# A change to a kernel

A Trainium2 kernel in raw Bass. Each change is traced through the code before it is run; then its result is given, and at the end why.

## The inputs

From the reference program:

~~~python
kernel_name = 'mk_xattn_seq_d1_seqx_r2_07db13'
_drawn_inputs = setup_inputs
def setup_inputs(seed: int=0):
    np.random.seed(seed)
    _w = jnp.asarray
    def _rec_inputs():
        import jax
        import jax.numpy as jnp
        _rk = jax.random.key(seed)
        x = -7.109e-05 + 0.9999 * jax.random.normal(jax.random.fold_in(_rk, 1), (8, 224, 512), jnp.float32)
        _lenS = 224 - jax.random.randint(jax.random.fold_in(_rk, 7), (8,), 0, max(1, 224 // 4) + 1, jnp.int32)
        _lenS2 = 750 - jax.random.randint(jax.random.fold_in(_rk, 8), (8,), 0, max(1, 750 // 4) + 1, jnp.int32)
        _ctx_1024P = jax.random.normal(jax.random.fold_in(_rk, 11), (8, 16, 512), jnp.float32)
        _ctx_1024c = jax.random.dirichlet(jax.random.fold_in(_rk, 511), 0.3 * jnp.ones((16,), jnp.float32), (8, 750))
        _ctx_1024t = jnp.einsum('bsk,bkd->bsd', _ctx_1024c, _ctx_1024P)
        _ctx_1024t = _ctx_1024t * jax.lax.rsqrt(jnp.mean(jnp.square(_ctx_1024t)) + 1e-12) * 0.953939
        ctx_1024 = -5.72187e-05 + 0.999849 * (_ctx_1024t + 0.3 * jax.random.normal(jax.random.fold_in(_rk, 611), (8, 750, 512), jnp.float32))
        return (x, ctx_1024)
    x, ctx_1024 = _rec_inputs()
    def _L0_xattn_setup():
        import jax, jax.numpy as jnp
        import numpy as np
        TOPK = 10
        NUM_HEADS = 16
        key = jax.random.key(seed)
        ks = jax.random.split(key, 8)
        B, N, S, D = (32, 1024, 1024, 512)
        sc = 1.0 / np.sqrt(D)
        return {'base_hidden': jax.random.normal(ks[0], (B, N, D), jnp.float32), 'scaffold_hidden': jax.random.normal(ks[1], (B, S, D), jnp.float32), 'in_proj_w': jax.random.normal(ks[2], (3 * D, D), jnp.float32) * sc, 'in_proj_b': jax.random.normal(ks[3], (3 * D,), jnp.float32) * 0.02, 'out_w': jax.random.normal(ks[4], (D, D), jnp.float32) * sc, 'out_b': jax.random.normal(ks[5], (D,), jnp.float32) * 0.02, 'score_w': jax.random.normal(ks[6], (1, D), jnp.float32) * sc, 'score_b': jax.random.normal(ks[7], (1,), jnp.float32) * 0.02}
    _L0_xattn_all = _L0_xattn_setup()
    _L0_xattn_in = {k: v for k, v in _L0_xattn_all.items() if k in ('in_proj_w', 'in_proj_b', 'out_w', 'out_b', 'score_w', 'score_b')}
    del _L0_xattn_all
    return {'x': x, 'ctx_1024': ctx_1024, 'L0_xattn_in_proj_w': _L0_xattn_in['in_proj_w'], 'L0_xattn_in_proj_b': _L0_xattn_in['in_proj_b'], 'L0_xattn_out_w': _L0_xattn_in['out_w'], 'L0_xattn_out_b': _L0_xattn_in['out_b'], 'L0_xattn_score_w': _L0_xattn_in['score_w'], 'L0_xattn_score_b': _L0_xattn_in['score_b']}
def setup_inputs(seed=0):
    import zlib
    import numpy as np
    out = dict(_drawn_inputs(seed))
    spreads = {}
    factors = {'L0_xattn_in_proj_b': 8.0, 'L0_xattn_out_b': 8.0}
    for name, (base, spread) in spreads.items():
        noise = np.random.default_rng([zlib.crc32(name.encode()), seed]).standard_normal(out[name].shape)
        drawn = base * np.exp(spread * noise) if base else spread * noise
        out[name] = jnp.asarray(drawn.astype(out[name].dtype))
    for name, factor in factors.items():
        out[name] = (out[name] * factor).astype(out[name].dtype)
    return out
~~~

## The kernel

This version passes the check below.

~~~python
from contextlib import ExitStack
import concourse.bass as bass
from concourse import mybir
F32 = mybir.dt.float32
I32 = mybir.dt.int32
U32 = mybir.dt.uint32
ALU = mybir.AluOpType
ACT = mybir.ActivationFunctionType
AX = mybir.AxisListType
RMAX = bass.bass_isa.ReduceOp.max
B, N, D, S = 8, 224, 512, 750
HEADS, TOPK = 16, 10
DH = D // HEADS
P = 128
DT = D // P
HPT = P // DH
S_T = 6
S_P = S // S_T
BANK_T = S_T // 2
X_P = N // 2
HQ = HEADS * TOPK
GROUPS = [(0, 2), (2, B)]
GB = max(b1 - b0 for b0, b1 in GROUPS)
BQ = B * TOPK
SCALE = float(DH) ** -0.5
LOWEST = -3.4028234663852886e38
QK_STEPS = DT + 1
QK_UNITS = 2 * QK_STEPS
WARM_SCORES, WARM_CHOICE, WARM_GATHER = 12, 10, 12
CTX_MAIN = 120
def build(nc, x, ctx_rows, ctx_cols, wq, wk, wv, wo, in_bias, out_b, score_w, score_b, out):
    x_rows = x.rearrange("b n d -> (b n) d")
    out_rows = out.rearrange("b n d -> (b n) d")
    x_pairs = x.rearrange("b (p j) d -> p b j d", j=2)
    out_pairs = out.rearrange("b (p j) d -> p b j d", j=2)
    stack = ExitStack()
    with stack:
        def sb(name, shape, dt=F32):
            return stack.enter_context(nc.sbuf_tensor(name, shape, dt))
        def ps(name, shape):
            return stack.enter_context(nc.psum_tensor(name, shape, F32))
        def sem(name):
            return stack.enter_context(nc.semaphore(name))
        x_sb = sb("x_sb", [X_P, B, 2, D])
        wq_sb = sb("wq_sb", [P, DT, D])
        wk_sb = sb("wk_sb", [P, DT, D])
        wv_sb = sb("wv_sb", [P, DT, D])
        wo_sb = sb("wo_sb", [P, DT, D])
        bias_sb = sb("bias_sb", [P, 3, DT])
        out_b_sb = sb("out_b_sb", [BQ, D])
        score_w_sb = sb("score_w_sb", [X_P, D])
        score_b_sb = sb("score_b_sb", [GB, 1])
        ctx_c = [sb(f"ctx_c{n}", [P, DT, S_T, S_P]) for n in range(2)]
        ctx_r = [sb(f"ctx_r{n}", [S_P, S_T, D]) for n in range(2)]
        ident = sb("ident", [P, P])
        ones = sb("ones", [P, P])
        own_batch = sb("own_batch", [GB, GB, TOPK])
        row_base_i = sb("row_base_i", [GB, len(GROUPS)], I32)
        row_base = sb("row_base", [GB, len(GROUPS)])
        products = [sb(f"product{j}", [X_P, D]) for j in range(2)]
        scores = sb("scores", [X_P, 2, B])
        score_rows = sb("score_rows", [GB, N])
        score_rest = sb("score_rest", [GB, N])
        top = sb("top", [GB, 16])
        top_idx = sb("top_idx", [GB, 16], U32)
        idx_diag = sb("idx_diag", [GB, len(GROUPS), BQ])
        row_idx = [sb(f"row_idx{g}", [b1 * TOPK, 1], U32) for g, (b0, b1) in enumerate(GROUPS)]
        picked = [sb(f"picked{g}", [b1 * TOPK, D]) for g, (b0, b1) in enumerate(GROUPS)]
        picked_T = [sb(f"picked_T{g}", [P, DT, b1 * TOPK]) for g, (b0, b1) in enumerate(GROUPS)]
        key_bias = sb("key_bias", [P, DT, P])
        q_diag = [sb(f"q_diag{g}", [P, DT, b1 - b0, HPT, TOPK])
                  for g, (b0, b1) in enumerate(GROUPS)]
        qk = sb("qk", [P, B, QK_STEPS, HQ])
        col_max = sb("col_max", [S_P, HQ])
        all_max = sb("all_max", [S_P, HQ])
        shift = sb("shift", [S_P, HQ])
        probs = [sb(f"probs{n}", [S_P, S_T, HQ]) for n in range(2)]
        prob_sum = [sb(f"prob_sum{n}", [S_P, HQ]) for n in range(2)]
        inv_sum = sb("inv_sum", [P, HQ])
        mix = sb("mix", [P, DT, HEADS, BQ])
        o_T = sb("o_T", [P, DT, BQ])
        y_sb = sb("y_sb", [BQ, D])
        logits_ps = [ps(f"logits_ps{n}", [P, 2, 512]) for n in range(2)]
        mix_ps = [ps(f"mix_ps{n}", [P, 512]) for n in range(2)]
        misc_ps = [ps(f"misc_ps{n}", [P, 512]) for n in range(2)]
        x_in = [sem(f"x_in{b}") for b in range(B)]
        score_w_in, score_b_in, bias_in, out_b_in = sem("score_w_in"), sem("score_b_in"), sem("bias_in"), sem("out_b_in")
        wq_in, wk_in, wv_in, wo_in = sem("wq_in"), sem("wk_in"), sem("wv_in"), sem("wo_in")
        ctx_c_in = [sem(f"ctx_c_in{n}") for n in range(2)]
        ctx_r_in = [sem(f"ctx_r_in{n}") for n in range(2)]
        consts_cleared, consts_done, vec_consts = sem("consts_cleared"), sem("consts_done"), sem("vec_consts")
        scored, scores_T, topk_step = sem("scored"), sem("scores_T"), sem("topk_step")
        idx_diag_done, idx_moved, idx_ready = sem("idx_diag_done"), sem("idx_moved"), sem("idx_ready")
        gathered = [sem(f"gathered{g}") for g in range(len(GROUPS))]
        picked_T_ps, picked_T_done = sem("picked_T_ps"), sem("picked_T_done")
        q_ps, q_done = sem("q_ps"), sem("q_done")
        qk_ps, qk_done = sem("qk_ps"), sem("qk_done")
        logits_done, max_done, max_step, shift_done = sem("logits_done"), sem("max_done"), sem("max_step"), sem("shift_done")
        shifted, exp_done, sum_done, den_done = sem("shifted"), sem("exp_done"), sem("sum_done"), sem("den_done")
        inv_done = sem("inv_done")
        mix_ready = [sem(f"mix_ready{n}") for n in range(2)]
        mix_out = [sem(f"mix_out{n}") for n in range(2)]
        o_ps, o_done, y_ps, y_done = sem("o_ps"), sem("o_done"), sem("y_ps"), sem("y_done")
        x_copied, scattered = sem("x_copied"), sem("scattered")
        block = stack.enter_context(nc.Block())
        @block.sync
        def _(sp):
            def load_cols(b, n):
                sp.dma_start(ctx_c[n][:, :, :, :], ctx_cols[b, :, :, :, :]).then_inc(ctx_c_in[n], 16)
            def load_rows(b, n):
                sp.dma_start(ctx_r[n][0:CTX_MAIN, :, :], ctx_rows[b, 0:CTX_MAIN, :, :]).then_inc(ctx_r_in[n], 16)
                sp.dma_start(ctx_r[n][CTX_MAIN:S_P, :, :], ctx_rows[b, CTX_MAIN:S_P, :, :]).then_inc(ctx_r_in[n], 16)
            def load_x(b0, b1):
                for b in range(b0, b1):
                    sp.dma_start(x_sb[:, b, :, :], x_pairs[:, b, :, :]).then_inc(x_in[b], 16)
            def copy_x(b):
                sp.dma_start(out_pairs[:, b, :, :], x_sb[:, b, :, :]).then_inc(x_copied, 16)
            load_x(*GROUPS[0])
            sp.dma_start(wq_sb[:, :, :], wq).then_inc(wq_in, 16)
            sp.dma_start(wk_sb[:, :, :], wk).then_inc(wk_in, 16)
            load_x(GROUPS[1][0], GROUPS[1][0] + 2)
            sp.wait_ge(gathered[0], 16)
            load_cols(0, 0)
            load_cols(1, 1)
            load_x(GROUPS[1][0] + 2, B)
            load_rows(0, 0)
            sp.wait_ge(gathered[1], 16)
            load_rows(1, 1)
            for b in range(B):
                sp.wait_ge(x_in[b], 16)
            with sp.Fori(0, B // 2 - 1) as i:
                for n in range(2):
                    b = i * 2 + (2 + n)
                    sp.wait_ge(logits_done, i * 2 + (1 + n))
                    load_cols(b, n)
                    sp.wait_ge(mix_ready[1], i * 2 + (1 + n))
                    load_rows(b, n)
                    copy_x(i * 2 + n)
            copy_x(B - 2)
            copy_x(B - 1)
            sp.dma_start(wv_sb[:, :, :], wv).then_inc(wv_in, 16)
            sp.dma_start(wo_sb[:, :, :], wo).then_inc(wo_in, 16)
            sp.wait_ge(scattered, 16)
        @block.gpsimd
        def _(pool):
            pool.memset(ident[:, :], 0.0).then_inc(consts_cleared, 1)
            pool.memset(own_batch[:, :, :], 0.0).then_inc(consts_cleared, 1)
            pool.memset(idx_diag[:, :, :], 0.0).then_inc(consts_done, 1)
            pool.wait_ge(consts_cleared, 2)
            pool.affine_select(out=ident[:, :], in_=ident[:, :], compare_op=ALU.not_equal, fill=1.0,
                               base=0, pattern=[[-1, P]], channel_multiplier=1).then_inc(consts_done, 1)
            pool.affine_select(out=own_batch[:, :, :], in_=own_batch[:, :, :], compare_op=ALU.not_equal, fill=1.0,
                               base=0, pattern=[[-1, GB], [0, TOPK]], channel_multiplier=1).then_inc(consts_done, 1)
            pool.iota(row_base_i[:, :], pattern=[[GROUPS[1][0] * N, len(GROUPS)]], base=0, channel_multiplier=N)\
                .then_inc(consts_done, 1)
            def gather(g):
                pool.wait_ge(idx_ready, g + 1)
                pool.indirect_dma_start(out=picked[g][:, :], out_offset=None, in_=x_rows,
                                        in_offset=bass.IndirectOffsetOnAxis(ap=row_idx[g][:, 0:1], axis=0))\
                    .then_inc(gathered[g], 16)
            gather(0)
            for b in range(B):
                if b in (GROUPS[0][0], GROUPS[1][0]):
                    pool.wait_ge(qk_done, QK_UNITS if b < GROUPS[1][0] else 2 * QK_UNITS)
                pool.wait_ge(max_done, b + 1)
                pool.wait_ge(shifted, b)
                pool.tensor_tensor(col_max[:, :], col_max[:, :], qk[0:S_P, b, DT, :], ALU.add).then_inc(max_step, 1)
                pool.wait_ge(max_step, b * 2 + 1)
                pool.partition_all_reduce(all_max[:, :], col_max[:, :], S_P, RMAX).then_inc(max_step, 1)
                pool.wait_ge(max_step, b * 2 + 2)
                pool.tensor_tensor(shift[:, :], qk[0:S_P, b, DT, :], all_max[:, :], ALU.subtract).then_inc(shift_done, 1)
                if b == 0:
                    gather(1)
            pool.wait_ge(x_copied, 16 * B)
            pool.wait_ge(y_done, 1)
            pool.indirect_dma_start(out=out_rows, out_offset=bass.IndirectOffsetOnAxis(ap=row_idx[1][:, 0:1], axis=0),
                                    in_=y_sb[:, :], in_offset=None).then_inc(scattered, 16)
        @block.scalar
        def _(act):
            act.dma_start(score_w_sb[:, :], score_w.broadcast_to([X_P, D])).then_inc(score_w_in, 16)
            act.dma_start(score_b_sb[:, :], score_b.broadcast_to([GB, 1])).then_inc(score_b_in, 16)
            act.dma_start(bias_sb[:, :, :], in_bias).then_inc(bias_in, 16)
            def copy_queries(g):
                b0, b1 = GROUPS[g]
                act.wait_ge(picked_T_ps, g + 1)
                nc.scalar.activation(picked_T[g][:, :, :], misc_ps[1][:, 0:DT * b1 * TOPK]
                                     .rearrange("p (t q) -> p t q", t=DT), ACT.Copy).then_inc(picked_T_done, 1)
                for u in range(QK_UNITS):
                    step, half = u // 2, u % 2
                    act.wait_ge(qk_ps, g * QK_UNITS + u + 1)
                    nc.scalar.activation(
                        qk[:, b0:b1, step, half * (HQ // 2):(half + 1) * (HQ // 2)].rearrange("p b (e c) -> p e b c", e=2),
                        misc_ps[u % 2][:, 0:HQ // 2 * (b1 - b0)].rearrange("p (e b c) -> p e b c", e=2, b=b1 - b0),
                        ACT.Copy).then_inc(qk_done, 1)
            def exponential(b, n):
                act.wait_ge(shifted, b + 1)
                nc.scalar.activation(probs[n][:, :, :], probs[n][:, :, :], ACT.Exp, scale=SCALE).then_inc(exp_done, 1)
            copy_queries(0)
            act.dma_start(out_b_sb[:, :], out_b.broadcast_to([BQ, D])).then_inc(out_b_in, 16)
            exponential(0, 0)
            exponential(1, 1)
            copy_queries(1)
            with act.Fori(1, B // 2) as i:
                exponential(i * 2, 0)
                exponential(i * 2 + 1, 1)
        @block.vector
        def _(dve):
            def score(b):
                dve.wait_ge(x_in[b], 16)
                for j in range(2):
                    if b:
                        dve.wait_ge(scored, 2 * b + j - 1)
                    nc.vector.tensor_tensor_reduce(
                        out=products[j][:, :], in0=x_sb[:, b, j, :], in1=score_w_sb[:, :], scale=1.0, scalar=0.0,
                        op0=ALU.mult, op1=ALU.add, accum_out=scores[:, j, b:b + 1]).then_inc(scored, 1)
            def choose(g):
                b0, b1 = GROUPS[g]
                nb = b1 - b0
                steps = [0]
                def link(ins):
                    steps[0] += 1
                    ins.then_inc(topk_step, 1)
                    dve.wait_ge(topk_step, 6 * g + steps[0])
                dve.wait_ge(scores_T, g + 1)
                link(nc.vector.tensor_scalar(
                    score_rows[0:nb, :].rearrange("b (p j) -> b j p", j=2),
                    logits_ps[0][0:nb, 0, 0:N].rearrange("b (j p) -> b j p", j=2), score_b_sb[0:nb, 0:1], None, ALU.add))
                link(nc.vector.max(top[0:nb, 0:8], score_rows[0:nb, :]))
                link(nc.vector.max_index(top_idx[0:nb, 0:8], top[0:nb, 0:8], score_rows[0:nb, :]))
                link(nc.vector.match_replace(score_rest[0:nb, :], top[0:nb, 0:8], score_rows[0:nb, :], LOWEST))
                link(nc.vector.max(top[0:nb, 8:16], score_rest[0:nb, :]))
                link(nc.vector.max_index(top_idx[0:nb, 8:16], top[0:nb, 8:16], score_rest[0:nb, :]))
                nc.vector.scalar_tensor_tensor(
                    out=idx_diag[0:nb, g, b0 * TOPK:b1 * TOPK].rearrange("p (b q) -> p b q", q=TOPK),
                    in0=top_idx[0:nb, 0:TOPK].unsqueeze(1).broadcast_to([nb, nb, TOPK]),
                    scalar=row_base[0:nb, g:g + 1], in1=own_batch[0:nb, 0:nb, :], op0=ALU.add, op1=ALU.mult)\
                    .then_inc(idx_diag_done, 1)
            def move_idx(g):
                dve.wait_ge(idx_moved, g + 1)
                nc.vector.tensor_copy(row_idx[g][:, :], logits_ps[0][0:GROUPS[g][1] * TOPK, 1, 0:1]).then_inc(idx_ready, 1)
            def spread_queries(g):
                b0, b1 = GROUPS[g]
                nb = b1 - b0
                dve.wait_ge(q_ps, g + 1)
                for h in range(HPT):
                    rows = slice(h * DH, (h + 1) * DH)
                    last = nc.vector.tensor_tensor(
                        q_diag[g][rows, :, :, h, :],
                        misc_ps[0][rows, 0:DT * nb * TOPK].rearrange("p (t b q) -> p t b q", t=DT, b=nb),
                        bias_sb[rows, 0, :].unsqueeze(2).unsqueeze(3).broadcast_to([DH, DT, nb, TOPK]), ALU.add)
                last.then_inc(q_done, 1)
            def tiles(n):
                return logits_ps[n][0:S_P, :, 0:BANK_T * HQ].rearrange("p k (t c) -> p k t c", t=BANK_T)
            def find_max(b, n):
                dve.wait_ge(logits_done, b + 1)
                nc.vector.tensor_reduce(col_max[:, :], tiles(n).rearrange("p k t c -> p c k t"), AX.XY, ALU.max)\
                    .then_inc(max_done, 1)
            def subtract_max(b, n, waits_mix):
                dve.wait_ge(shift_done, b + 1)
                if waits_mix:
                    dve.wait_ge(mix_ready[1], b - 1)
                nc.vector.tensor_tensor(
                    probs[n][:, :, :].rearrange("p (k t) c -> p k t c", k=2), tiles(n),
                    shift[:, :].unsqueeze(1).unsqueeze(2).broadcast_to([S_P, 2, BANK_T, HQ]), ALU.add)\
                    .then_inc(shifted, 1)
            def sum_probs(b, n, waits_den):
                dve.wait_ge(exp_done, b + 1)
                if waits_den:
                    dve.wait_ge(den_done, b - 1)
                nc.vector.tensor_reduce(prob_sum[n][:, :], probs[n][:, :, :].rearrange("p t c -> p c t"), AX.X, ALU.add)\
                    .then_inc(sum_done, 1)
            def invert(b):
                dve.wait_ge(den_done, b + 1)
                if not isinstance(b, int) or b:
                    dve.wait_ge(mix_out[1], b)
                nc.vector.reciprocal(inv_sum[:, :], misc_ps[0][:, 0:HQ]).then_inc(inv_done, 1)
            def normalise(b, half):
                dve.wait_ge(inv_done, b + 1)
                dve.wait_ge(mix_ready[half], b + 1)
                nc.vector.tensor_tensor(
                    mix[:, 2 * half:2 * half + 2, :, bass.ds(b * TOPK, TOPK)],
                    mix_ps[half][:, 0:2 * HQ].rearrange("p (t h q) -> p t h q", t=2, h=HEADS),
                    inv_sum[:, :].rearrange("p (h q) -> p h q", h=HEADS).unsqueeze(1).broadcast_to([P, 2, HEADS, TOPK]),
                    ALU.mult).then_inc(mix_out[half], 1)
            def batch(b, n, waits=True):
                find_max(b, n)
                invert(b - 1)
                normalise(b - 1, 0)
                subtract_max(b, n, waits)
                normalise(b - 1, 1)
                sum_probs(b, n, waits)
            def finish_heads(k, c0, c1):
                dve.wait_ge(o_ps, k + 1)
                nc.vector.tensor_tensor(
                    o_T[:, :, c0:c1], misc_ps[1][:, 0:DT * (c1 - c0)].rearrange("p (t q) -> p t q", t=DT),
                    bias_sb[:, 2, :].unsqueeze(2).broadcast_to([P, DT, c1 - c0]), ALU.add).then_inc(o_done, 1)
            def finish_output():
                dve.wait_ge(out_b_in, 16)
                dve.wait_ge(y_ps, 1)
                nc.vector.tensor_tensor(y_sb[:, :], logits_ps[0][0:BQ, 0, :], out_b_sb[:, :], ALU.add).then_inc(y_done, 1)
            for g in range(len(GROUPS)):
                nc.vector.memset(q_diag[g][:, :, :, :, :], 0.0).then_inc(vec_consts, 1)
            nc.vector.memset(ones[:, :], 1.0).then_inc(vec_consts, 1)
            dve.wait_ge(consts_done, 4)
            nc.vector.tensor_copy(row_base[:, :], row_base_i[:, :]).then_inc(vec_consts, 1)
            dve.wait_ge(vec_consts, 4)
            dve.wait_ge(score_w_in, 16)
            score(0)
            score(1)
            dve.wait_ge(score_b_in, 16)
            choose(0)
            move_idx(0)
            dve.wait_ge(bias_in, 16)
            nc.vector.tensor_copy(key_bias[:, :, :], bias_sb[:, 1, :].unsqueeze(2).broadcast_to([P, DT, P]))\
                .then_inc(vec_consts, 1)
            spread_queries(0)
            score(2)
            score(3)
            score(4)
            score(5)
            find_max(0, 0)
            score(6)
            score(7)
            subtract_max(0, 0, False)
            sum_probs(0, 0, False)
            choose(1)
            find_max(1, 1)
            invert(0)
            move_idx(1)
            normalise(0, 0)
            subtract_max(1, 1, False)
            normalise(0, 1)
            sum_probs(1, 1, False)
            invert(1)
            normalise(1, 0)
            normalise(1, 1)
            spread_queries(1)
            find_max(2, 0)
            subtract_max(2, 0, True)
            sum_probs(2, 0, True)
            with dve.Fori(1, B // 2 - 1) as i:
                batch(i * 2 + 1, 1)
                batch(i * 2 + 2, 0)
            batch(B - 1, 1)
            finish_heads(0, 0, BQ - TOPK)
            invert(B - 1)
            normalise(B - 1, 0)
            normalise(B - 1, 1)
            finish_heads(1, BQ - TOPK, BQ)
            finish_output()
        @block.tensor
        def _(pe):
            def keep_warm(n):
                for _ in range(n):
                    nc.tensor.matmul(mix_ps[1][:, 0:P], ones[:, :], ones[:, :], start=True, stop=True)
            def transpose_scores(g):
                b0, b1 = GROUPS[g]
                pe.wait_ge(scored, 2 * b1)
                if g:
                    pe.wait_ge(shifted, 1)
                for j in range(2):
                    last = nc.tensor.transpose(logits_ps[0][0:b1 - b0, 0, j * X_P:(j + 1) * X_P],
                                               scores[:, j, b0:b1], ident[0:X_P, 0:X_P])
                last.then_inc(scores_T, 1)
            def move_idx(g):
                pe.wait_ge(idx_diag_done, g + 1)
                for k in range(g + 1):
                    b0, b1 = GROUPS[k]
                    last = nc.tensor.matmul(logits_ps[0][0:GROUPS[g][1] * TOPK, 1, 0:1],
                                            idx_diag[0:b1 - b0, k, 0:GROUPS[g][1] * TOPK], ones[0:b1 - b0, 0:1],
                                            start=(k == 0), stop=(k == g))
                last.then_inc(idx_moved, 1)
            def transpose_picked(g):
                nq = GROUPS[g][1] * TOPK
                pe.wait_ge(gathered[g], 16)
                if g:
                    pe.wait_ge(qk_done, g * QK_UNITS)
                for t in range(DT):
                    last = nc.tensor.transpose(misc_ps[1][:, t * nq:(t + 1) * nq], picked[g][:, t * P:(t + 1) * P],
                                               ident[0:nq, 0:nq])
                last.then_inc(picked_T_ps, 1)
            def project_queries(g):
                b0, b1 = GROUPS[g]
                nq = (b1 - b0) * TOPK
                pe.wait_ge(picked_T_done, g + 1)
                if g:
                    pe.wait_ge(inv_done, 2)
                for e in range(DT):
                    for t in range(DT):
                        last = nc.tensor.matmul(misc_ps[0][:, e * nq:(e + 1) * nq], wq_sb[:, t, e * P:(e + 1) * P],
                                                picked_T[g][:, t, b0 * TOPK:b1 * TOPK], start=(t == 0), stop=(t == DT - 1))
                last.then_inc(q_ps, 1)
            def fold_keys(g):
                w = HPT * TOPK * (GROUPS[g][1] - GROUPS[g][0])
                pe.wait_ge(q_done, g + 1)
                for u in range(QK_UNITS):
                    step, half = u // 2, u % 2
                    if u >= 2:
                        pe.wait_ge(qk_done, g * QK_UNITS + u - 1)
                    for k in range(2):
                        e = 2 * half + k
                        keys = wk_sb[:, e, step * P:(step + 1) * P] if step < DT else key_bias[:, e, :]
                        last = nc.tensor.matmul(misc_ps[u % 2][:, k * w:(k + 1) * w], keys,
                                                q_diag[g][:, e, :, :, :].rearrange("p b h q -> p (b h q)"),
                                                start=True, stop=True)
                    last.then_inc(qk_ps, 1)
            def logits(b, n, use, waits_slot):
                pe.wait_ge(ctx_c_in[n], use * 16 + 16)
                if waits_slot:
                    pe.wait_ge(shifted, b - 1)
                for t in range(S_T):
                    for f in range(DT):
                        last = nc.tensor.matmul(
                            logits_ps[n][0:S_P, t // BANK_T, (t % BANK_T) * HQ:(t % BANK_T + 1) * HQ],
                            ctx_c[n][:, f, t, :], qk[:, b, f, :], start=(f == 0), stop=(f == DT - 1))
                last.then_inc(logits_done, 1)
            def weigh(b, n, use, between=None):
                pe.wait_ge(ctx_r_in[n], use * 32 + 32)
                pe.wait_ge(exp_done, b + 1)
                for half in range(2):
                    if not isinstance(b, int) or b:
                        pe.wait_ge(mix_out[half], b)
                    for f in range(2):
                        for t in range(S_T):
                            c = (2 * half + f) * P
                            last = nc.tensor.matmul(mix_ps[half][:, f * HQ:(f + 1) * HQ], ctx_r[n][:, t, c:c + P],
                                                    probs[n][:, t, :], start=(t == 0), stop=(t == S_T - 1))
                    last.then_inc(mix_ready[half], 1)
                    if half == 0:
                        pe.wait_ge(sum_done, b + 1)
                        if not isinstance(b, int) or b:
                            pe.wait_ge(inv_done, b)
                        nc.tensor.matmul(misc_ps[0][:, 0:HQ], ones[0:S_P, :], prob_sum[n][:, :],
                                         start=True, stop=True).then_inc(den_done, 1)
                        if between is not None:
                            move_idx(between)
            def project_values(k, b0, b1):
                for half in range(2):
                    pe.wait_ge(mix_out[half], b1)
                w = (b1 - b0) * TOPK
                if k:
                    pe.wait_ge(o_done, k)
                for e in range(DT):
                    for t in range(DT):
                        for h in range(HPT):
                            c = e * P + h * DH
                            last = nc.tensor.matmul(misc_ps[1][h * DH:(h + 1) * DH, e * w:(e + 1) * w],
                                                    wv_sb[:, t, c:c + DH], mix[:, t, e * HPT + h, b0 * TOPK:b1 * TOPK],
                                                    start=(t == 0), stop=(t == DT - 1), skip_group_check=True)
                last.then_inc(o_ps, 1)
            def project_output():
                pe.wait_ge(o_done, 2)
                for e in range(DT):
                    last = nc.tensor.matmul(logits_ps[0][0:BQ, 0, :], o_T[:, e, :], wo_sb[:, e, :],
                                            start=(e == 0), stop=(e == DT - 1))
                last.then_inc(y_ps, 1)
            pe.wait_ge(consts_done, 4)
            pe.wait_ge(vec_consts, 3)
            keep_warm(WARM_SCORES)
            transpose_scores(0)
            keep_warm(WARM_CHOICE)
            move_idx(0)
            keep_warm(WARM_GATHER)
            transpose_picked(0)
            pe.wait_ge(wq_in, 16)
            project_queries(0)
            pe.wait_ge(wk_in, 16)
            pe.wait_ge(vec_consts, 5)
            fold_keys(0)
            pe.wait_ge(qk_done, QK_UNITS)
            logits(0, 0, 0, False)
            logits(1, 1, 0, False)
            transpose_scores(1)
            weigh(0, 0, 0, between=1)
            weigh(1, 1, 0)
            transpose_picked(1)
            project_queries(1)
            fold_keys(1)
            pe.wait_ge(qk_done, 2 * QK_UNITS)
            pe.wait_ge(idx_ready, 2)
            logits(2, 0, 1, True)
            with pe.Fori(1, B // 2 - 1) as i:
                logits(i * 2 + 1, 1, i, True)
                weigh(i * 2, 0, i)
                logits(i * 2 + 2, 0, i + 1, True)
                weigh(i * 2 + 1, 1, i)
            logits(B - 1, 1, B // 2 - 1, True)
            weigh(B - 2, 0, B // 2 - 1)
            pe.wait_ge(wv_in, 16)
            project_values(0, 0, B - 1)
            weigh(B - 1, 1, B // 2 - 1)
            project_values(1, B - 1, B)
            pe.wait_ge(wo_in, 16)
            project_output()
def kernel(x, ctx_1024, L0_xattn_in_proj_w, L0_xattn_in_proj_b, L0_xattn_out_w, L0_xattn_out_b,
           L0_xattn_score_w, L0_xattn_score_b):
    import numpy as np
    import concourse.bacc as bacc
    from concourse.bass_utils import run_bass_kernel_spmd
    ctx = np.asarray(ctx_1024)
    in_w = np.asarray(L0_xattn_in_proj_w)
    def in_major(w):
        return w.reshape(D, DT, P).transpose(2, 1, 0)
    arrays = {
        "x": np.asarray(x),
        "ctx_rows": ctx.reshape(B, S_P, S_T, D),
        "ctx_cols": ctx.reshape(B, S_P, S_T, DT, P).transpose(0, 4, 3, 2, 1),
        "wq": in_major(in_w[0:D]),
        "wk": in_w[D:2 * D].reshape(DT, P, D).transpose(1, 0, 2),
        "wv": in_major(in_w[2 * D:3 * D]),
        "wo": in_major(np.asarray(L0_xattn_out_w)),
        "in_bias": np.asarray(L0_xattn_in_proj_b).reshape(3, DT, P).transpose(2, 0, 1),
        "out_b": np.asarray(L0_xattn_out_b).reshape(1, D),
        "score_w": np.asarray(L0_xattn_score_w).reshape(1, D),
        "score_b": np.asarray(L0_xattn_score_b).reshape(1, 1),
    }
    nc = bacc.Bacc("TRN2", target_bir_lowering=False, num_devices=1)
    feeds, args = {}, []
    for name, a in arrays.items():
        a = np.ascontiguousarray(a)
        feeds[name + "_dram"] = a
        args.append(nc.dram_tensor(name + "_dram", a.shape, mybir.dt.from_np(a.dtype), kind="ExternalInput").ap())
    out = nc.dram_tensor("out_dram", (B, N, D), F32, kind="ExternalOutput").ap()
    build(nc, *args, out)
    return run_bass_kernel_spmd(nc, [feeds], core_ids=[0]).results[0]["out_dram"]
~~~

## The check

Each version is built for the chip and then run in the instruction-level simulator with its race detector on. The run must end, and the outputs must be finite and agree with the reference within bounds. A version can fail by a data race, a semaphore race, a deadlock, NaN or inf, wrong values, a read of memory that it has not written, or a refusal by the build. The simulator fills memory that was never written with NaN and refuses most reads of bytes that still belong to an earlier tile. The race detector takes semaphore waits and drains, with what follows from them, as order. Queue order serves between TensorE's matmuls and transposes, except in the row-tile case below; on another engine it does not order a compute instruction's write after an earlier compute instruction's read, whatever the distance. It also counts as data races, when nothing orders them, two engines on one PSUM bank and 32-partition quadrant, reads included; two matmuls from different row tiles of one tiling mode into one bank and quadrant; and two Pool instructions in which different Q7 cores both read or both write the same 16 partitions, the cores being counted from each operand's start partition. A wait on an engine's compute instruction covers its earlier compute instructions. Most reads of SBUF or PSUM bytes last written under another tensor's name are refused, padding included.

## Change 1, to the kernel above

~~~diff
--- before.py
+++ after.py
@@ -26,7 +26,7 @@
 LOWEST = -3.4028234663852886e38
 QK_STEPS = DT + 1
 QK_UNITS = 2 * QK_STEPS
-WARM_SCORES, WARM_CHOICE, WARM_GATHER = 12, 10, 12
+WARM_SCORES, WARM_CHOICE, WARM_GATHER = 22, 15, 16
 CTX_MAIN = 120
 def build(nc, x, ctx_rows, ctx_cols, wq, wk, wv, wo, in_bias, out_b, score_w, score_b, out):
     x_rows = x.rearrange("b n d -> (b n) d")
@@ -83,6 +83,7 @@
         logits_ps = [ps(f"logits_ps{n}", [P, 2, 512]) for n in range(2)]
         mix_ps = [ps(f"mix_ps{n}", [P, 512]) for n in range(2)]
         misc_ps = [ps(f"misc_ps{n}", [P, 512]) for n in range(2)]
+        fold_ps = misc_ps + mix_ps
         x_in = [sem(f"x_in{b}") for b in range(B)]
         score_w_in, score_b_in, bias_in, out_b_in = sem("score_w_in"), sem("score_b_in"), sem("bias_in"), sem("out_b_in")
         wq_in, wk_in, wv_in, wo_in = sem("wq_in"), sem("wk_in"), sem("wv_in"), sem("wo_in")
@@ -124,7 +125,6 @@
             load_cols(1, 1)
             load_x(GROUPS[1][0] + 2, B)
             load_rows(0, 0)
-            sp.wait_ge(gathered[1], 16)
             load_rows(1, 1)
             for b in range(B):
                 sp.wait_ge(x_in[b], 16)
@@ -169,7 +169,7 @@
                 pool.partition_all_reduce(all_max[:, :], col_max[:, :], S_P, RMAX).then_inc(max_step, 1)
                 pool.wait_ge(max_step, b * 2 + 2)
                 pool.tensor_tensor(shift[:, :], qk[0:S_P, b, DT, :], all_max[:, :], ALU.subtract).then_inc(shift_done, 1)
-                if b == 0:
+                if b == 1:
                     gather(1)
             pool.wait_ge(x_copied, 16 * B)
             pool.wait_ge(y_done, 1)
@@ -190,7 +190,7 @@
                     act.wait_ge(qk_ps, g * QK_UNITS + u + 1)
                     nc.scalar.activation(
                         qk[:, b0:b1, step, half * (HQ // 2):(half + 1) * (HQ // 2)].rearrange("p b (e c) -> p e b c", e=2),
-                        misc_ps[u % 2][:, 0:HQ // 2 * (b1 - b0)].rearrange("p (e b c) -> p e b c", e=2, b=b1 - b0),
+                        fold_ps[u % 4][:, 0:HQ // 2 * (b1 - b0)].rearrange("p (e b c) -> p e b c", e=2, b=b1 - b0),
                         ACT.Copy).then_inc(qk_done, 1)
             def exponential(b, n):
                 act.wait_ge(shifted, b + 1)
@@ -322,15 +322,15 @@
             score(6)
             score(7)
             subtract_max(0, 0, False)
+            find_max(1, 1)
             sum_probs(0, 0, False)
             choose(1)
-            find_max(1, 1)
+            subtract_max(1, 1, False)
+            move_idx(1)
             invert(0)
-            move_idx(1)
             normalise(0, 0)
-            subtract_max(1, 1, False)
+            sum_probs(1, 1, False)
             normalise(0, 1)
-            sum_probs(1, 1, False)
             invert(1)
             normalise(1, 0)
             normalise(1, 1)
@@ -395,12 +395,14 @@
                 pe.wait_ge(q_done, g + 1)
                 for u in range(QK_UNITS):
                     step, half = u // 2, u % 2
-                    if u >= 2:
-                        pe.wait_ge(qk_done, g * QK_UNITS + u - 1)
+                    if u >= 4:
+                        pe.wait_ge(qk_done, g * QK_UNITS + u - 3)
+                    elif u >= 2 and g:
+                        pe.wait_ge(mix_out[u - 2], GROUPS[0][1])
                     for k in range(2):
                         e = 2 * half + k
                         keys = wk_sb[:, e, step * P:(step + 1) * P] if step < DT else key_bias[:, e, :]
-                        last = nc.tensor.matmul(misc_ps[u % 2][:, k * w:(k + 1) * w], keys,
+                        last = nc.tensor.matmul(fold_ps[u % 4][:, k * w:(k + 1) * w], keys,
                                                 q_diag[g][:, e, :, :, :].rearrange("p b h q -> p (b h q)"),
                                                 start=True, stop=True)
                     last.then_inc(qk_ps, 1)
@@ -462,11 +464,14 @@
             move_idx(0)
             keep_warm(WARM_GATHER)
             transpose_picked(0)
+            keep_warm(2)
             pe.wait_ge(wq_in, 16)
             project_queries(0)
+            keep_warm(5)
             pe.wait_ge(wk_in, 16)
             pe.wait_ge(vec_consts, 5)
             fold_keys(0)
+            keep_warm(3)
             pe.wait_ge(qk_done, QK_UNITS)
             logits(0, 0, 0, False)
             logits(1, 1, 0, False)
~~~

### Trace

1. The hunks in order.
 - `WARM_*` become 22, 15, 16: more dummy matmuls into `mix_ps[1][:, 0:P]`.
 - `fold_ps = misc_ps + mix_ps` gives the list misc 0, misc 1, mix 0, mix 1. It allocates nothing.
 - sync: the wait on `gathered[1]` before `load_rows(1, 1)` goes.
 - Pool: `gather(1)` moves from after b=0 to after b=1.
 - scalar `copy_queries`: reads `fold_ps[u % 4]` instead of `misc_ps[u % 2]`.
 - vector: `find_max(1,1)`, `subtract_max(1,1)`, `move_idx(1)`, `invert(0)` and `sum_probs(1,1)` are reordered.
 - tensor `fold_keys`: writes `fold_ps[u % 4]`, with new waits on `qk_done` and `mix_out`.
 - tensor main line: `keep_warm(2)`, `keep_warm(5)` and `keep_warm(3)` are added around group 0.

2. Warm counts. Does any engine read `mix_ps[1]` before the first fold? Its readers are `normalise(…, 1)`, which waits on `mix_ready`, and the new copy, which waits on `qk_ps`. Both come after these matmuls in the tensor queue. `ones` is memset to 1.0 under `vec_consts` and `pe.wait_ge(vec_consts, 3)` precedes. The vector engine increments that semaphore for two `q_diag` memsets and then `ones`, so 3 covers it. Closed.

3. The removed sync wait. `load_rows(1, 1)` fills `ctx_r[1]` for the first time, and its first reader `weigh(1, 1, 0)` waits `ctx_r_in[1] >= 32`. No earlier access to `ctx_r[1]` exists. The next refill, b=3, waits `mix_ready[1] >= 2`. The `gathered[1]` wait protected no buffer here: the gather reads DRAM `x` and writes `picked[1]`. Closed.

4. `gather(1)` after b=1, for a cycle.
 - Pool at b=1 waits `max_done >= 2`, which `find_max(1,1)` supplies from `logits_done >= 2`. It also waits `shifted >= 1`, supplied by `subtract_max(0,0)`. It emits `shift_done` 2 and then waits `idx_ready >= 2`.
 - Vector runs `sum_probs(0)`, `choose(1)` (`scores_T >= 2`: tensor needs `scored >= 16` and `shifted >= 1`, both earlier on vector), `subtract_max(1,1)` (`shift_done >= 2`, emitted before the gather), then `move_idx(1)`, which waits `idx_moved >= 2`.
 - Tensor reaches that inside `weigh(0)`: `exp_done >= 1`, `sum_done >= 1` and `idx_diag_done >= 2` are all earlier than the vector's wait, and for b=0 there is no `mix_out` wait. No cycle.

5. The rest of the early tensor and vector line. `invert(0)` needs `den_done >= 1`, incremented before `move_idx(between)`. `normalise(0,0)` gives `mix_out[0]` = 1. `weigh(1)` half 0 waits `exp_done >= 2` (from `shifted` 2) and `mix_out[0] >= 1`. Its denominator waits `sum_done >= 2`, given by `sum_probs(1,1)` directly after `normalise(0,0)`. Half 1 waits `mix_out[1] >= 1`, from `normalise(0,1)`. Everything proceeds.

6. Do the reordered vector steps overwrite `col_max` or `shift`? `find_max(1,1)` writes `col_max` after `subtract_max(0)` waited `shift_done >= 1`, which follows Pool's all-reduce read through `max_step >= 2`. Pool writes `shift` for b=1 only after `shifted >= 1`. `subtract_max(1,1)` reads `logits_ps[1]` while tensor `move_idx(1)` writes `logits_ps[0]` bank 1, a different bank. Closed by those waits.

7. `fold_keys` for g=1. Units 0 and 1 use misc 0 and 1: `q_done >= 2` follows the vector read of misc 0, and `picked_T_done >= 2` the scalar read of misc 1. Unit 2 writes `mix_ps[0]` after `mix_out[0] >= 2`, and unit 3 writes `mix_ps[1]` after `mix_out[1] >= 2`, so `normalise(1, half)` has read them. `GROUPS[0][1]` is 2. Both normalise calls stand before `spread_queries(1)`, so there is no deadlock. Width: w = 4·10·6 = 240 and 2w = 480 fp32, inside one 512-word bank. After it, `qk_done >= 20` precedes `logits(2)`.

8. `fold_keys` for g=0, by hand. QK_UNITS = 10, w = 80.
 - u=0..3 write misc 0, misc 1, mix 0, mix 1 with no further wait. Earlier writes to mix 1 are tensor's own `keep_warm`.
 - u=4 waits `qk_done >= 1`, so copy 0 is done with misc 0. u=7 waits `qk_done >= 4`, so copy 3 is done with mix 1.
 - u=8 (misc 0) waits `qk_done >= 5`, u=9 (misc 1) waits `qk_done >= 6`. Copies 0 to 5 are then known complete.
 The reuse distance of four is right within the loop.

9. The lines after the loop are `keep_warm(3)` and only then `pe.wait_ge(qk_done, QK_UNITS)`. `keep_warm` issues
 `nc.tensor.matmul(mix_ps[1][:, 0:P], ones[:, :], ones[:, :], start=True, stop=True)`.
 Is the last fold into `mix_ps[1]` already copied out? That unit is u=7, since 7 % 4 = 3. Its copy on scalar reads `fold_ps[3][:, 0:160]` and raises `qk_done` to 8. The strongest `qk_done` value tensor has waited for is 6, at u=9. No other wait lies between u=9 and the dummies. Copy 7 waits only `qk_ps >= 8`, which u=7 itself provides.

10. Could another chain bring copy 7 before the dummies? Tensor waits `wk_in`, `vec_consts` and `q_done` before the loop, none after it, so nothing transitively covers scalar's copies 6 and 7. The dummy writes partitions 0–127, columns 0–127 of the bank; copy 7 reads partitions 0–127, columns 0–159. They are the same bytes, in the same bank and in all four quadrants. The Trainium skill's page "PSUM — Partial Sum Buffer" says that a TensorE write and a ScalarE read on one bank and quadrant at once raise `PSUM_COLLISION`, with no arbitration. In the preceding code the dummies' bank was never a fold bank, so this pair is new. If the dummy lands before the read, `qk` would also get 128.0 in those columns.

11. The other two additions. `keep_warm(2)` and `keep_warm(5)` stand before `fold_keys(0)`, where `mix_ps[1]` has no reader on any engine, and fold u=3 overwrites it in tensor order with `start=True`. Closed. `weigh(0)` writes both mix banks after `qk_done >= 10`, so the folds' copies are over by then.

12. Weighing. The waits for the reordered vector work, the later gather and the four-bank rotation all hold. The fault is `keep_warm(3)` directly after `fold_keys(0)`: it rewrites `mix_ps[1]` with copy 7 still unordered, because the highest `qk_done` awaited is 6 and 8 is needed. The lack of order holds on every schedule, while corrupted values depend on timing, so the forecast is a data race between tensor and scalar on that PSUM bank.

Verdict before the run: it fails with a data race (chance of passing: 3 in 100).

### Result

The version failed with a data race.

~~~text
PsumBankConflict: PSUM bank conflict (core 0): Activation READ(mix_ps1) and the earlier PE WRITE(mix_ps1) both use PSUM bank 5, partitions 0-31, and nothing orders them: the earlier instruction is PE instruction #106 and engine Activation is only synchronized with PE instructions through #99.
Prior Instruction I-658 :  PE Matmult out=[dt.float32@mix_ps1_set:[[512, 128], [1, 128]]] in=[dt.float32@ones_set:[[128, 128], [1, 128]], dt.float32@ones_set:[[128, 128], [1, 128]]] start_tensor_calc=True stop_tensor_calc=True tile_size=(128, 128) tile_position=(0, 0) 
Current Instruction I-251 : ACT Activation wait:S[qk_ps]>=8 out=[dt.float32@qk_set+560:[[6400, 128], [40, 2], [800, 2], [1, 40]]] in=[dt.float32@mix_ps1_set:[[512, 128], [1, 160]], 0, 1, 0] func=ActivationFunctionType.Copy  update:S[qk_done]++1
~~~

## Trying a fix

Steps 9 and 10 found this. PE #106, I-658, is the first dummy of `keep_warm(3)`; Activation I-251, waiting `qk_ps` >= 8, is copy 7. PE #99, its synchronization limit, must end u=7. Tensor has awaited only `qk_done` >= 6, whereas the dummy needs 8.

~~~diff
--- before.py
+++ after.py
@@ -472,4 +472,5 @@
             pe.wait_ge(vec_consts, 5)
             fold_keys(0)
+            pe.wait_ge(qk_done, QK_UNITS - 2)
             keep_warm(3)
             pe.wait_ge(qk_done, QK_UNITS)
~~~

`QK_UNITS - 2` is 8, the count that copy 7 itself brings, so its read of `mix_ps[1]` ends before the dummies write. Copies 8 and 9 read misc banks and may still overlap the dummies. All needed folds are already issued, so the new wait cannot deadlock, and later mix writers follow in tensor order. The remaining risk is a hidden fault in the reordered vector work or the later gather, whose waits all recount as sufficient. Chance of passing: 92 in 100.

The patched version passed the check.

The run confirms that a wait for copy 7 ahead of the three dummies ends the conflict; the patched version was not run on a chip. The text before the run names the wrong dummy: counting the tensor engine's matmuls and transposes from 1, u=7 ends at #99, units 8 and 9 are #100 to #103, and the dummies are #104 to #106, so I-658 is the last dummy of `keep_warm(3)`, not the first; all three lack the order. The patch cures the fault. It gives up the dummies' overlap with copies 6 and 7, but not with 8 and 9. Moving `keep_warm(3)` below `pe.wait_ge(qk_done, QK_UNITS)` would also order them, at the cost of that remaining overlap. No run tested the other hunks alone.

## Why change 1 failed

The rule is that a TensorE write and a ScalarE read of one PSUM bank and quadrant need an order; it stands in the check and on the PSUM skill page. Before the change the folds used the misc banks alone, so dummies in `mix_ps[1]` needed no wait on a copy.

A chip would be open to harm: wrong read data on overlap, and an early dummy would leave 128.0 in columns of `qk`. Neither was run.

The trace in hindsight. The forecast was right, and steps 9 and 10 decided it; both hold.

Step 2 says of the bank's readers "Both come after these matmuls in the tensor queue"; it speaks of the `WARM_*` dummies, which all precede the first fold. The dummies of `keep_warm(3)` are treated separately in steps 9 and 10.

The result settles step 10's question whether another chain orders copy 7: none does. The patched version keeps the reordering, the later gather and the four-bank rotation, and it passed with them, though no run tested them alone.

To carry over. When a PSUM bank that takes dummy warm-up matmuls is also made a rotating work buffer, compare the semaphore value already awaited at each dummy call with the value the bank's last reader raises.
